# A change to a kernel

A Trainium2 kernel in Tile for eight cores. Each change is traced through the code before it is run; then its result is given, and at the end why.

## The inputs

From the reference program:

~~~python
kernel_name = 'mk_macaron_d1_jaxref_r8_3621d6'
_drawn_inputs = setup_float32
def setup_float32(seed: int=0):
    np.random.seed(seed)
    _w = jnp.asarray
    def _L0_attn_setup():
        import jax, jax.numpy as jnp
        import numpy as np
        B, N, DE, H, DH = (2, 128, 128, 16, 64)
        DK = H * DH
        MIN_EXP = -30.0
        EPS = 0.0001
        key = jax.random.key(0)
        ks = jax.random.split(key, 8)
        def g(i, shape, sc=1.0):
            return jax.random.normal(ks[i], shape, jnp.float32) * sc
        freqs = 10000.0 ** (-np.arange(DH // 2, dtype=np.float64) / (DH // 2))
        omega = jnp.asarray(np.tile(freqs[None, :], (H, 1)), jnp.float32)
        return {'x': g(0, (B, N, DE)), 'Wq': g(1, (DE, 2 * DK), 1.0 / np.sqrt(DE)), 'Wk': g(2, (DE, 2 * DK), 1.0 / np.sqrt(DE)), 'Wv': g(3, (DE, 2 * DK), 1.0 / np.sqrt(DE)), 'Wo': g(4, (2 * DK, DE), 1.0 / np.sqrt(2 * DK)), 'omega': omega, 'mu_raw': g(5, (H,)) - 2.0, 'sigma_raw': g(6, (H,)), 'eta_raw': jnp.ones((H,), jnp.float32), 'gamma_raw': jnp.ones((H,), jnp.float32), 'tau': jnp.ones((H,), jnp.float32), 'nu_raw': jnp.ones((H,), jnp.float32) * 4.0}
    _L0_attn_in = _L0_attn_setup()
    def _L0_ffn_setup():
        import jax, jax.numpy as jnp
        import numpy as np
        B, S, D = (4, 256, 128)
        E, K = (8, 2)
        H = 176
        key = jax.random.key(0)
        kx, kr, k1, k2, k3 = jax.random.split(key, 5)
        s = 0.02
        return {'x': jax.random.normal(kx, (B, S, D), dtype=jnp.float32), 'w_router': jax.random.normal(kr, (E, D), dtype=jnp.float32) * s, 'w1': jax.random.normal(k1, (E, D, H), dtype=jnp.float32) * s, 'w2': jax.random.normal(k2, (E, H, D), dtype=jnp.float32) * s, 'w3': jax.random.normal(k3, (E, D, H), dtype=jnp.float32) * s}
    _L0_ffn_in = _L0_ffn_setup()
    _d = {'L0_attn_x': _L0_attn_in['x'], 'L0_attn_Wq': _L0_attn_in['Wq'], 'L0_attn_Wk': _L0_attn_in['Wk'], 'L0_attn_Wv': _L0_attn_in['Wv'], 'L0_attn_Wo': _L0_attn_in['Wo'], 'L0_attn_omega': _L0_attn_in['omega'], 'L0_attn_mu_raw': _L0_attn_in['mu_raw'], 'L0_attn_sigma_raw': _L0_attn_in['sigma_raw'], 'L0_attn_eta_raw': _L0_attn_in['eta_raw'], 'L0_attn_gamma_raw': _L0_attn_in['gamma_raw'], 'L0_attn_tau': _L0_attn_in['tau'], 'L0_attn_nu_raw': _L0_attn_in['nu_raw'], 'L0_ffn_w_router': _L0_ffn_in['w_router'], 'L0_ffn_w1': _L0_ffn_in['w1'], 'L0_ffn_w2': _L0_ffn_in['w2'], 'L0_ffn_w3': _L0_ffn_in['w3']}
    _x0 = _d['L0_attn_x']
    _d['L0_attn_x'] = jax.random.normal(jax.random.fold_in(jax.random.key(0), 1), (8, 512, 128), dtype=_x0.dtype)
    del _x0
    return _d
def setup_float32(seed=0):
    import zlib
    import numpy as np
    out = dict(_drawn_inputs(seed))
    spreads = {'L0_attn_eta_raw': (1.0, 0.6),
     'L0_attn_gamma_raw': (1.0, 0.6),
     'L0_attn_tau': (1.0, 0.2),
     'L0_attn_nu_raw': (4.0, 0.6)}
    factors = {'L0_ffn_w_router': 8.0, 'L0_ffn_w1': 8.0, 'L0_ffn_w2': 8.0, 'L0_ffn_w3': 8.0}
    for name, (base, spread) in spreads.items():
        noise = np.random.default_rng([zlib.crc32(name.encode()), seed]).standard_normal(out[name].shape)
        drawn = base * np.exp(spread * noise) if base else spread * noise
        out[name] = jnp.asarray(drawn.astype(out[name].dtype))
    for name, factor in factors.items():
        out[name] = (out[name] * factor).astype(out[name].dtype)
    return out
def setup_inputs():
    return {k: jnp.asarray(v).astype(jnp.bfloat16) for k, v in setup_float32(0).items()}
~~~

## The kernel

This version passes the check below. Lines that stand in the diff are not repeated here, as marked.

~~~python
import math
import concourse.bass as bass
import concourse.tile as tile
from concourse import mybir
A = mybir.ActivationFunctionType
O = mybir.AluOpType
F32, BF, F32R, I32 = mybir.dt.float32, mybir.dt.bfloat16, mybir.dt.float32r, mybir.dt.int32
GROUPS = [list(range(8))]
C8 = ("core_a", "core_b", "hbm")
NG = 4
MAGIC = 12582912.0
TWO_PI = 2.0 * math.pi
PI_HI = 6.28125
PI_LO = TWO_PI - PI_HI
def input_shard_spec():
    spec = {"L0_attn_x": (None, C8, None), "L0_attn_omega": (C8, None)}
    for n in ("mu_raw", "sigma_raw", "eta_raw", "gamma_raw", "tau", "nu_raw"):
        spec["L0_attn_" + n] = (C8,)
    return spec
def kernel(tc, ins, outs):
    nc = tc.nc
    V, S, P, T = nc.vector, nc.scalar, nc.gpsimd, nc.tensor
# ... lines 23 to 32 stand in the diff
        pm = es.enter_context(tc.tile_pool(name="pm", bufs=2, space=bass.MemoryType.PSUM))
        py = es.enter_context(tc.tile_pool(name="py", bufs=1, space=bass.MemoryType.PSUM))
        def mmt(shape, dtype=F32, name="mm"):
            return pm.tile(shape, dtype, name=name, tag="mm")
        xb = cst.tile([128, NG, 128], BF, name="xb")
        xflat = x[:, :, :].rearrange("(g b) f d -> (b f) g d", g=NG)
        for g in range(NG):
# ... lines 40 to 51 stand in the diff
        w1 = cst.tile([128, 8, 176], BF, name="w1")
# ... lines 53 to 59 stand in the diff
        wkk = cst.tile([128, 2, 128], BF, name="wkk")
        wv = cst.tile([128, 2, 128], BF, name="wv")
        wo = cst.tile([128, 2, 128], BF, name="wo")
        for t, n in ((wq, "Wq"), (wkk, "Wk"), (wv, "Wv")):
            nc.sync.dma_start(out=t[:], in_=ins["L0_attn_" + n][:, :].rearrange("d (c k) -> d c k", c=2)[:, :, bass.ds(pid * 128, 128)])
        nc.sync.dma_start(out=wo[:], in_=ins["L0_attn_Wo"][:, :].rearrange("(c k) d -> k c d", c=2)[bass.ds(pid * 128, 128), :, :])
        identf = cst.tile([128, 128], F32, name="identf")
        identb = cst.tile([128, 128], BF, name="identb")
        P.memset(identf[:], 0.0)
        P.affine_select(out=identf[:], in_=identf[:], pattern=[[-1, 128]], compare_op=O.not_equal, fill=1.0, base=0, channel_multiplier=1)
        V.tensor_copy(identb[:], identf[:])
        mask = cst.tile([128, 128], F32, name="mask")
        P.memset(mask[:], 0.0)
        P.affine_select(out=mask[:], in_=mask[:], pattern=[[-1, 128]], compare_op=O.is_ge, fill=-1e20, base=0, channel_multiplier=1)
        sel = cst.tile([128, 2, 2], BF, name="sel")
        V.memset(sel[:], 0.0)
# ... lines 76 to 91 stand in the diff
        S.activation(em[:], pf[:, 0, :], A.Exp, scale=-1.0)
        V.tensor_scalar(em[:], em[:], 1.0, None, O.add)
        mu = cst.tile([128, 2], F32, name="mu")
        V.reciprocal(mu[:], em[:])
        V.tensor_scalar(mu[:], mu[:], 1e-4, None, O.add)
        sp = cst.tile([128, 4, 2], F32, name="sp")
        ab = cst.tile([128, 4, 2], F32, name="ab")
        S.activation(ab[:], pf[:, 1:5, :], A.Abs)
        S.activation(ab[:], ab[:], A.Exp, scale=-1.0)
        S.activation(ab[:], ab[:], A.Ln, bias=1.0)
        V.scalar_tensor_tensor(out=sp[:], in0=pf[:, 1:5, :], scalar=0.0, in1=ab[:], op0=O.max, op1=O.add)
        rmu = cst.tile([128, 2], F32, name="rmu")
        V.reciprocal(rmu[:], mu[:])
        nA = cst.tile([128, 2], F32, name="nA")
        V.scalar_tensor_tensor(out=nA[:], in0=sp[:, 0, :], scalar=-0.5, in1=rmu[:], op0=O.mult, op1=O.mult)
        AB = cst.tile([128, 2], F32, name="AB")
        V.tensor_tensor(out=AB[:], in0=sp[:, 1, :], in1=sp[:, 2, :], op=O.add)
        V.tensor_tensor(out=AB[:], in0=AB[:], in1=nA[:], op=O.subtract)
        nlnu = cst.tile([128, 2], F32, name="nlnu")
        S.activation(nlnu[:], sp[:, 3, :], A.Ln)
        V.tensor_scalar(nlnu[:], nlnu[:], -1.0, None, O.mult)
        coef = cst.tile([128, 2], F32, name="coef")
        V.tensor_scalar(coef[:], sp[:, 3, :], 64.0, -0.5, O.add, O.mult)
        V.tensor_tensor(out=coef[:], in0=coef[:], in1=pf[:, 5, :], op=O.mult)
        cz = cst.tile([128, 2], F32, name="cz")
        V.tensor_scalar(cz[:], coef[:], 0.0, -1e-12, O.is_equal, O.mult)
        V.tensor_tensor(out=coef[:], in0=coef[:], in1=cz[:], op=O.add)
        rc = cst.tile([128, 2], F32, name="rc")
        V.reciprocal(rc[:], coef[:])
        rc32 = cst.tile([128, 2], F32, name="rc32")
        V.tensor_scalar(rc32[:], rc[:], -32.0, None, O.mult)
        nmu = cst.tile([128, 2], F32, name="nmu")
        V.tensor_scalar(nmu[:], mu[:], -1.0, None, O.mult)
# ... lines 125 to 134 stand in the diff
            e2 = wk1.tile([128, 512], F32, name="e2")
            S.activation(e2[:], cl[:, 0, :], A.Exp, scale=2.0)
            lv = wk1.tile([128, 512], F32, name="lv")
            S.activation(lv[:], e2[:], A.Ln, scale=nA[:, hs], bias=AB[:, hs])
# ... lines 139 to 254 stand in the diff
                for j, (w, scl) in enumerate(((wq, 1.0), (wkk, -2.0))):
                    p1 = mmt([128, 512])
                    T.matmul(p1[:], w[:, c, :], xt)
                    S.activation(QK[:, c, j, :], p1[:], A.Copy, scale=scl)
            Vp = wk.tile([128, 4, 256], BF, name="Vp")
            for half in range(2):
                p1 = mmt([128, 512])
                for k in range(2):
                    J = 2 * half + k
                    T.matmul(p1[:, 256 * k : 256 * k + 256], xt[:, 128 * J : 128 * J + 128], M[:])
# ... lines 265 to 270 stand in the diff
                    for c in range(2):
# ... lines 272 to 277 stand in the diff
                    P.tensor_tensor(
                        out=DG[:, h, j, :, :],
                        in0=identf[:].unsqueeze(1).to_broadcast([128, 4, 128]),
# ... lines 281 to 350 stand in the diff
~~~

## The check

Each version is built for the chip and then run in the instruction-level simulator with its race detector on. The run must end, and the outputs must be finite and agree with the reference within bounds. A version can fail by a data race, a semaphore race, a deadlock, NaN or inf, wrong values, a read of memory that it has not written, or a refusal by the build. The simulator fills memory that was never written with NaN and refuses most reads of bytes that still belong to an earlier tile. Tile gives a tile its slot at its first write; tiles of one tag take their slots in the order in which the code first writes them, while other ready work may be reordered; a deadlock over slots is found when the kernel is built.

## Change 1, to the kernel above

~~~diff
--- before.py
+++ after.py
@@ -23,10 +23,13 @@
     out = outs[0]
     x = ins["L0_attn_x"]
     from contextlib import ExitStack
+    ACT = mybir.EngineType.Activation
     with ExitStack() as es:
+        es.enter_context(tc.manual_schedule(engines={ACT, mybir.EngineType.PE}))
         cst = es.enter_context(tc.tile_pool(name="cst", bufs=1))
         wk = es.enter_context(tc.tile_pool(name="wk", bufs=2))
         wk1 = es.enter_context(tc.tile_pool(name="wk1", bufs=1))
+        fw = es.enter_context(tc.tile_pool(name="fw", bufs=1))
         wk3 = es.enter_context(tc.tile_pool(name="wk3", bufs=3))
         px = es.enter_context(tc.tile_pool(name="px", bufs=3, space=bass.MemoryType.PSUM))
         pt = es.enter_context(tc.tile_pool(name="pt", bufs=2, space=bass.MemoryType.PSUM))
@@ -40,12 +43,12 @@
             nc.sync.dma_start(out=xb[:, g, :], in_=x[2 * g : 2 * g + 2, :, :].rearrange("b f d -> (b f) d"))
         prm = cst.tile([128, 6, 2], BF, name="prm")
         for k, n in enumerate(("mu_raw", "sigma_raw", "eta_raw", "gamma_raw", "nu_raw", "tau")):
-            nc.scalar.dma_start(out=prm[:, k, :], in_=ins["L0_attn_" + n][:].unsqueeze(0).to_broadcast([128, 2]))
+            nc.sync.dma_start(out=prm[:, k, :], in_=ins["L0_attn_" + n][:].unsqueeze(0).to_broadcast([128, 2]))
         omb = cst.tile([128, 1], BF, name="omb")
         om_d = ins["L0_attn_omega"]
         for h in range(2):
             for s in range(2):
-                nc.scalar.dma_start(out=omb[64 * h + 32 * s : 64 * h + 32 * s + 32, 0:1], in_=om_d[h, :].unsqueeze(1))
+                nc.sync.dma_start(out=omb[64 * h + 32 * s : 64 * h + 32 * s + 32, 0:1], in_=om_d[h, :].unsqueeze(1))
         wrT_b = cst.tile([128, 8], BF, name="wrT_b")
         wr_b = cst.tile([8, 128], BF, name="wr_b")
         nc.sync.dma_start(out=wr_b[:], in_=ins["L0_ffn_w_router"][:, :])
@@ -53,7 +56,7 @@
         w3 = cst.tile([128, 8, 176], BF, name="w3")
         w2 = cst.tile([128, 11, 128], BF, name="w2")
         nc.sync.dma_start(out=w1[:], in_=ins["L0_ffn_w1"][:, :, :].rearrange("e d h -> d e h"))
-        nc.scalar.dma_start(out=w3[:], in_=ins["L0_ffn_w3"][:, :, :].rearrange("e d h -> d e h"))
+        nc.sync.dma_start(out=w3[:], in_=ins["L0_ffn_w3"][:, :, :].rearrange("e d h -> d e h"))
         nc.sync.dma_start(out=w2[:], in_=ins["L0_ffn_w2"][:, :, :].rearrange("e h d -> (e h) d").rearrange("(c p) d -> p c d", p=128))
         pid = nc.sync.partition_id()
         wq = cst.tile([128, 2, 128], BF, name="wq")
@@ -76,16 +79,140 @@
         for h in range(2):
             V.memset(sel[64 * h : 64 * h + 64, 0, h : h + 1], 1.0)
             V.memset(sel[64 * h : 64 * h + 64, 1, h : h + 1], 0.25)
-        io = cst.tile([128, 3, 512], I32, name="io")
+        io = wk.tile([128, 3, 512], I32, name="io", tag="DG")
         P.iota(io[:, 0, :], pattern=[[-1, 512]], base=384, channel_multiplier=1)
         P.iota(io[:, 1, :], pattern=[[1, 512]], base=0, channel_multiplier=-1)
         P.iota(io[:, 2, :], pattern=[[1, 512]], base=0, channel_multiplier=0)
-        dtf = cst.tile([128, 3, 512], F32, name="dtf")
-        S.activation(dtf[:], io[:], A.Abs)
+        dtf = wk.tile([128, 3, 512], F32, name="dtf", tag="DG")
         ps = mmt([128, 8], BF)
         T.transpose(ps[:], wr_b[:], identb[0:8, 0:8])
         wrT = cst.tile([128, 8], F32, name="wrT")
         V.tensor_copy(wrT[:], ps[:])
+        eps = cst.tile([128, 1], F32, name="eps")
+        V.memset(eps[:], 1e-5)
+        mhalf = cst.tile([128, 1], F32, name="mhalf")
+        V.memset(mhalf[:], -0.5)
+        ebase = cst.tile([128, 8], F32, name="ebase")
+        V.memset(ebase[:], math.e)
+        def layernorm(src, dst):
+            st = wk.tile([128, 6], F32, name="ln_st")
+            mv = wk.tile([128, 2], F32, name="ln_mv")
+            V.bn_stats(out=st[:], in_=src)
+            V.bn_aggr(out=mv[:], in_=st[:])
+            rs = wk.tile([128, 1], F32, name="ln_rs")
+            V.tensor_scalar(rs[:], mv[:, 1:2], 1e-5, None, O.add)
+            P.tensor_tensor(out=rs[:], in0=rs[:], in1=mhalf[:], op=O.pow)
+            V.tensor_scalar(dst, src, mv[:, 0:1], rs[:], O.subtract, O.mult)
+        def ffn_route(src, xdt, pool_exp, tag):
+            xn = wk.tile([128, 128], F32, name="f_xn")
+            layernorm(src, xn[:])
+            pT = mmt([128, 128])
+            T.transpose(pT[:], xn[:], identf[:])
+            xTf = wk.tile([128, 128], F32, name="f_xTf")
+            xTb = fw.tile([128, 128], xdt, name="f_xTb" + tag)
+            V.tensor_copy(xTf[:], pT[:])
+            V.tensor_copy(xTb[:], pT[:])
+            pl = mmt([128, 8])
+            T.matmul(pl[:], xTf[:], wrT[:])
+            lg = wk.tile([128, 8], F32, name="f_lg")
+            V.tensor_copy(lg[:], pl[:])
+            top = wk.tile([128, 8], F32, name="f_top")
+            V.max(top[:], lg[:])
+            ex = wk.tile([128, 8], F32, name="f_ex")
+            sm = wk.tile([128, 1], F32, name="f_sm")
+            if pool_exp:
+                df = wk.tile([128, 8], F32, name="f_df")
+                V.tensor_scalar(df[:], lg[:], top[:, 0:1], None, O.subtract)
+                P.tensor_tensor(out=ex[:], in0=ebase[:], in1=df[:], op=O.pow)
+                V.reduce_sum(out=sm[:], in_=ex[:], axis=mybir.AxisListType.X)
+            else:
+                nm = wk.tile([128, 1], F32, name="f_nm")
+                V.tensor_scalar(nm[:], top[:, 0:1], -1.0, None, O.mult)
+                S.activation(ex[:], lg[:], A.Exp, bias=nm[:], accum_out=sm[:])
+            V.reciprocal(sm[:], sm[:])
+            gt = fw.tile([128, 8], F32, name="f_gt" + tag)
+            V.scalar_tensor_tensor(out=gt[:], in0=lg[:], scalar=top[:, 1:2], in1=ex[:], op0=O.is_ge, op1=O.mult)
+            V.tensor_scalar(gt[:], gt[:], sm[:], 0.5, O.mult, O.mult)
+            return xTb, gt
+        def ffn_experts(src, xTb, gt, wa, wb, dst):
+            hg = wk.tile([128, 1408], BF, name="f_hg")
+            for c in range(4):
+                pg = mmt([128, 352])
+                T.matmul(pg[:], xTb[:], wa[:, 2 * c : 2 * c + 2, :].rearrange("p e h -> p (e h)"))
+                sg = wk.tile([128, 352], F32, name="f_sg")
+                S.activation(sg[:], pg[:], A.Silu)
+                pu = mmt([128, 352])
+                T.matmul(pu[:], xTb[:], wb[:, 2 * c : 2 * c + 2, :].rearrange("p e h -> p (e h)"))
+                for e in range(2):
+                    V.scalar_tensor_tensor(
+                        out=hg[:, 352 * c + 176 * e : 352 * c + 176 * e + 176],
+                        in0=pu[:, 176 * e : 176 * e + 176],
+                        scalar=gt[:, 2 * c + e : 2 * c + e + 1],
+                        in1=sg[:, 176 * e : 176 * e + 176],
+                        op0=O.mult,
+                        op1=O.mult,
+                    )
+            hT = wk.tile([128, 11, 128], BF, name="f_hT")
+            for lo, hi in ((0, 8), (8, 11)):
+                ph = mmt([128, 128 * (hi - lo)], BF)
+                for c in range(lo, hi):
+                    T.transpose(ph[:, 128 * (c - lo) : 128 * (c - lo) + 128], hg[:, 128 * c : 128 * c + 128], identb[:])
+                V.tensor_copy(hT[:, lo:hi, :].rearrange("p c t -> p (c t)"), ph[:])
+            po = mmt([128, 128])
+            for c in range(11):
+                T.matmul(po[:], hT[:, c, :], w2[:, c, :], start=(c == 0), stop=(c == 10))
+            V.tensor_tensor(out=dst, in0=po[:], in1=src, op=O.add)
+        def exchange(dst, src, **pat):
+            with tc.collective(replica_groups=GROUPS, shared_outs=[dst], sems=1) as cc:
+                inc = cc.remote_dma_broadcast_einops(dst, src, remote_sem=cc.sems[0], **pat)
+                cc.wait_inc(cc.sems[0], inc, acquire=[dst])
+        w1r = cst.tile([128, 8, 176], F32R, name="w1r")
+        w3r = cst.tile([128, 8, 176], F32R, name="w3r")
+        S.copy(w1r[:], w1[:])
+        S.copy(w3r[:], w3[:])
+        x1 = cst.tile([128, NG, 128], F32, name="x1")
+        xT = [cst.tile([128, 2, 8, 64], BF, name=f"xT{g}") for g in range(NG)]
+        S.preload_act_table_set("natural_log_exp_and_others")
+        routed = [ffn_route(xb[:, g, :], F32R, False, str(g)) for g in range(NG)]
+        S.preload_act_table_set("silu_and_others")
+        for g in range(NG):
+            ffn_experts(xb[:, g, :], *routed[g], w1r, w3r, x1[:, g, :])
+            xn = wk.tile([128, 128], BF, name="a_xn")
+            layernorm(x1[:, g, :], xn[:])
+            pT = mmt([128, 128], BF)
+            T.transpose(pT[:], xn[:], identb[:])
+            mine = wk.tile([128, 2, 64], BF, name="a_mine")
+            V.tensor_copy(mine[:].rearrange("p b f -> p (b f)"), pT[:])
+            exchange(xT[g][:], mine[:], repeat="R p b f -> S p b R f")
+        S.activation(dtf[:], io[:], A.Abs)
+        M = cst.tile([128, 256], BF, name="M")
+        psv = mmt([128, 256], BF)
+        for c in range(2):
+            T.transpose(psv[:, 128 * c : 128 * c + 128], wv[:, c, :], identb[:])
+        wvT = cst.tile([128, 2, 128], BF, name="wvT")
+        V.tensor_copy(wvT[:].rearrange("p c d -> p (c d)"), psv[:])
+        psM = [mmt([128, 128]) for _ in range(2)]
+        for h in range(2):
+            r = slice(64 * h, 64 * h + 64)
+            for c in range(2):
+                T.matmul(psM[h][:], wvT[r, c, :], wo[r, c, :], start=(c == 0), stop=(c == 1))
+            V.tensor_copy(M[:, 128 * h : 128 * h + 128], psM[h][:])
+        om = cst.tile([128, 1], F32, name="om")
+        V.tensor_copy(om[:], omb[:])
+        for h in range(2):
+            V.tensor_scalar(om[64 * h + 32 : 64 * h + 64, :], om[64 * h + 32 : 64 * h + 64, :], -1.0, None, O.mult)
+        CS = cst.tile([128, 2, 512], BF, name="CS")
+        ang = wk1.tile([128, 2, 512], F32, name="ang", tag="M1")
+        rn = wk1.tile([128, 2, 512], F32, name="rn", tag="M2")
+        V.tensor_scalar(ang[:, 1, :], dtf[:, 2, :], om[:], None, O.mult)
+        V.tensor_scalar(ang[:, 0, :], dtf[:, 2, :], om[:], math.pi / 2, O.mult, O.add)
+        V.tensor_scalar(rn[:], ang[:], 1.0 / TWO_PI, MAGIC, O.mult, O.add)
+        V.tensor_scalar(rn[:], rn[:], -MAGIC, None, O.add)
+        V.scalar_tensor_tensor(out=ang[:], in0=rn[:], scalar=-PI_HI, in1=ang[:], op0=O.mult, op1=O.add)
+        V.scalar_tensor_tensor(out=ang[:], in0=rn[:], scalar=-PI_LO, in1=ang[:], op0=O.mult, op1=O.add)
+        V.tensor_scalar(ang[:], ang[:], 3.1415925, -3.1415925, O.min, O.max)
+        S.activation(CS[:], ang[:], A.Sin)
+        S.preload_act_table_set("natural_log_exp_and_others")
         pf = cst.tile([128, 6, 2], F32, name="pf")
         V.tensor_copy(pf[:], prm[:])
         em = cst.tile([128, 2], F32, name="em")
@@ -125,10 +252,11 @@
         EK = cst.tile([128, 2, 512], F32R, name="EK")
         EI = cst.tile([128, 2, 512], F32R, name="EI")
         RT = cst.tile([128, 2, 512], F32, name="RT")
+        RA = cst.tile([128, 2, 512], F32, name="RA")
         TT = cst.tile([128, 2, 512], F32, name="TT")
         for h in range(2):
             hs = slice(h, h + 1)
-            cl = wk1.tile([128, 2, 512], F32, name="cl")
+            cl = wk1.tile([128, 2, 512], F32, name="cl", tag="SQ")
             V.tensor_scalar(cl[:], dtf[:, 0:2, :], nmu[:, hs], -30.0, O.mult, O.max)
             S.activation(EK[:, h, :], cl[:, 1, :], A.Exp)
             S.activation(EI[:, h, :], cl[:, 0, :], A.Exp, scale=-1.0)
@@ -139,116 +267,12 @@
             V.tensor_tensor(out=e2[:], in0=cl[:, 0, :], in1=lv[:], op=O.subtract)
             S.activation(RT[:, h, :], e2[:], A.Exp, bias=nlnu[:, hs])
             V.tensor_scalar(TT[:, h, :], lv[:], rc32[:, hs], None, O.mult)
+            V.tensor_copy(RA[:, h, 0:128], RT[:, h, 384:512])
+            V.tensor_copy(RA[:, h, 128:512], RT[:, h, 128:512])
             V.scalar_tensor_tensor(out=TT[:, h, 384:512], in0=mask[:], scalar=rc[:, hs], in1=TT[:, h, 384:512], op0=O.mult, op1=O.add)
-        om = cst.tile([128, 1], F32, name="om")
-        V.tensor_copy(om[:], omb[:])
-        for h in range(2):
-            V.tensor_scalar(om[64 * h + 32 : 64 * h + 64, :], om[64 * h + 32 : 64 * h + 64, :], -1.0, None, O.mult)
-        CS = cst.tile([128, 2, 512], BF, name="CS")
-        ang = cst.tile([128, 2, 512], F32, name="ang")
-        rn = cst.tile([128, 2, 512], F32, name="rn")
-        V.tensor_scalar(ang[:, 1, :], dtf[:, 2, :], om[:], None, O.mult)
-        V.tensor_scalar(ang[:, 0, :], dtf[:, 2, :], om[:], math.pi / 2, O.mult, O.add)
-        V.tensor_scalar(rn[:], ang[:], 1.0 / TWO_PI, MAGIC, O.mult, O.add)
-        V.tensor_scalar(rn[:], rn[:], -MAGIC, None, O.add)
-        V.scalar_tensor_tensor(out=ang[:], in0=rn[:], scalar=-PI_HI, in1=ang[:], op0=O.mult, op1=O.add)
-        V.scalar_tensor_tensor(out=ang[:], in0=rn[:], scalar=-PI_LO, in1=ang[:], op0=O.mult, op1=O.add)
-        V.tensor_scalar(ang[:], ang[:], 3.1415925, -3.1415925, O.min, O.max)
-        S.activation(CS[:], ang[:], A.Sin)
-        M = cst.tile([128, 256], BF, name="M")
-        psv = mmt([128, 256], BF)
-        for c in range(2):
-            T.transpose(psv[:, 128 * c : 128 * c + 128], wv[:, c, :], identb[:])
-        wvT = cst.tile([128, 2, 128], BF, name="wvT")
-        V.tensor_copy(wvT[:].rearrange("p c d -> p (c d)"), psv[:])
-        psM = [mmt([128, 128]) for _ in range(2)]
-        for h in range(2):
-            r = slice(64 * h, 64 * h + 64)
-            for c in range(2):
-                T.matmul(psM[h][:], wvT[r, c, :], wo[r, c, :], start=(c == 0), stop=(c == 1))
-            V.tensor_copy(M[:, 128 * h : 128 * h + 128], psM[h][:])
-        eps = cst.tile([128, 1], F32, name="eps")
-        V.memset(eps[:], 1e-5)
-        mhalf = cst.tile([128, 1], F32, name="mhalf")
-        V.memset(mhalf[:], -0.5)
-        def layernorm(src, dst):
-            st = wk.tile([128, 6], F32, name="ln_st")
-            mv = wk.tile([128, 2], F32, name="ln_mv")
-            V.bn_stats(out=st[:], in_=src)
-            V.bn_aggr(out=mv[:], in_=st[:])
-            rs = wk.tile([128, 1], F32, name="ln_rs")
-            V.tensor_scalar(rs[:], mv[:, 1:2], 1e-5, None, O.add)
-            P.tensor_tensor(out=rs[:], in0=rs[:], in1=mhalf[:], op=O.pow)
-            V.tensor_scalar(dst, src, mv[:, 0:1], rs[:], O.subtract, O.mult)
-        def ffn(src, dst):
-            xn = wk.tile([128, 128], F32, name="f_xn")
-            layernorm(src, xn[:])
-            pT = mmt([128, 128])
-            T.transpose(pT[:], xn[:], identf[:])
-            xTf = wk.tile([128, 128], F32, name="f_xTf")
-            xTb = wk.tile([128, 128], BF, name="f_xTb")
-            S.copy(xTf[:], pT[:])
-            V.tensor_copy(xTb[:], pT[:])
-            pl = mmt([128, 8])
-            T.matmul(pl[:], xTf[:], wrT[:])
-            lg = wk.tile([128, 8], F32, name="f_lg")
-            V.tensor_copy(lg[:], pl[:])
-            top = wk.tile([128, 8], F32, name="f_top")
-            V.max(top[:], lg[:])
-            nm = wk.tile([128, 1], F32, name="f_nm")
-            V.tensor_scalar(nm[:], top[:, 0:1], -1.0, None, O.mult)
-            ex = wk.tile([128, 8], F32, name="f_ex")
-            sm = wk.tile([128, 1], F32, name="f_sm")
-            S.activation(ex[:], lg[:], A.Exp, bias=nm[:], accum_out=sm[:])
-            V.reciprocal(sm[:], sm[:])
-            gt = wk.tile([128, 8], F32, name="f_gt")
-            V.scalar_tensor_tensor(out=gt[:], in0=lg[:], scalar=top[:, 1:2], in1=ex[:], op0=O.is_ge, op1=O.mult)
-            V.tensor_scalar(gt[:], gt[:], sm[:], 0.5, O.mult, O.mult)
-            hg = wk.tile([128, 1408], BF, name="f_hg")
-            for c in range(4):
-                pg = mmt([128, 352])
-                T.matmul(pg[:], xTb[:], w1[:, 2 * c : 2 * c + 2, :].rearrange("p e h -> p (e h)"))
-                sg = wk.tile([128, 352], BF, name="f_sg")
-                S.activation(sg[:], pg[:], A.Silu)
-                pu = mmt([128, 352])
-                T.matmul(pu[:], xTb[:], w3[:, 2 * c : 2 * c + 2, :].rearrange("p e h -> p (e h)"))
-                for e in range(2):
-                    V.scalar_tensor_tensor(
-                        out=hg[:, 352 * c + 176 * e : 352 * c + 176 * e + 176],
-                        in0=pu[:, 176 * e : 176 * e + 176],
-                        scalar=gt[:, 2 * c + e : 2 * c + e + 1],
-                        in1=sg[:, 176 * e : 176 * e + 176],
-                        op0=O.mult,
-                        op1=O.mult,
-                    )
-            hT = wk.tile([128, 11, 128], BF, name="f_hT")
-            for lo, hi in ((0, 8), (8, 11)):
-                ph = mmt([128, 128 * (hi - lo)], BF)
-                for c in range(lo, hi):
-                    T.transpose(ph[:, 128 * (c - lo) : 128 * (c - lo) + 128], hg[:, 128 * c : 128 * c + 128], identb[:])
-                V.tensor_copy(hT[:, lo:hi, :].rearrange("p c t -> p (c t)"), ph[:])
-            po = mmt([128, 128])
-            for c in range(11):
-                T.matmul(po[:], hT[:, c, :], w2[:, c, :], start=(c == 0), stop=(c == 10))
-            V.tensor_tensor(out=dst, in0=po[:], in1=src, op=O.add)
-        def exchange(dst, src, **pat):
-            with tc.collective(replica_groups=GROUPS, shared_outs=[dst], sems=1) as cc:
-                inc = cc.remote_dma_broadcast_einops(dst, src, remote_sem=cc.sems[0], **pat)
-                cc.wait_inc(cc.sems[0], inc, acquire=[dst])
-        x1 = cst.tile([128, NG, 128], F32, name="x1")
-        xT = [cst.tile([128, 2, 8, 64], BF, name=f"xT{g}") for g in range(NG)]
-        for g in range(NG):
-            xf = wk.tile([128, 128], F32, name="xf")
-            V.tensor_copy(xf[:], xb[:, g, :])
-            ffn(xf[:], x1[:, g, :])
-            xn = wk.tile([128, 128], BF, name="a_xn")
-            layernorm(x1[:, g, :], xn[:])
-            pT = mmt([128, 128], BF)
-            T.transpose(pT[:], xn[:], identb[:])
-            mine = wk.tile([128, 2, 64], BF, name="a_mine")
-            V.tensor_copy(mine[:].rearrange("p b f -> p (b f)"), pT[:])
-            exchange(xT[g][:], mine[:], repeat="R p b f -> S p b R f")
-        def attention(b, ysrc):
+        prepped = {}
+        OFF = [0, 1024, 128, 512]
+        def prep_a(b):
             xt = xT[b // 2][:, b % 2, :, :].rearrange("p r f -> p (r f)")
             QK = wk.tile([128, 2, 2, 512], BF, name="QK")
             for c in range(2):
@@ -265,6 +289,9 @@
                 S.copy(Vp[:, 2 * half : 2 * half + 2, :].rearrange("p j m -> p (j m)"), p1[:])
             SQ = wk1.tile([128, 2, 2, 512], BF, name="SQ")
             P.tensor_tensor(out=SQ[:], in0=QK[:], in1=QK[:], op=O.mult)
+            prepped[b] = [QK, Vp, SQ]
+        def prep_b(b):
+            QK, Vp, SQ = prepped[b]
             pn = mmt([128, 2, 4, 2])
             for j in range(2):
                 for I in range(4):
@@ -272,6 +299,14 @@
                         T.matmul(pn[:, j, I, :], SQ[:, c, j, 128 * I : 128 * I + 128], sel[:, j, :], start=(c == 0), stop=(c == 1))
             nrm = wk.tile([128, 2, 4, 2], F32, name="nrm")
             V.tensor_copy(nrm[:], pn[:])
+            M1 = wk1.tile([128, 2, 2, 512], BF, name="M1")
+            M2 = wk1.tile([128, 2, 2, 512], BF, name="M2")
+            RO = wk.tile([128, 2, 2, 512], BF, name="RO")
+            f4 = "p c j t -> p (c j) t"
+            V.tensor_tensor(out=M1[:].rearrange(f4), in0=QK[:].rearrange(f4), in1=CS[:, 0, :].unsqueeze(1).to_broadcast([128, 4, 512]), op=O.mult)
+            V.tensor_tensor(out=M2[:].rearrange(f4), in0=QK[:].rearrange(f4), in1=CS[:, 1, :].unsqueeze(1).to_broadcast([128, 4, 512]), op=O.mult)
+            V.tensor_tensor(out=RO[:, 0], in0=M1[:, 0], in1=M2[:, 1], op=O.subtract)
+            V.tensor_tensor(out=RO[:, 1], in0=M1[:, 1], in1=M2[:, 0], op=O.add)
             DG = wk.tile([128, 2, 2, 4, 128], F32R, name="DG")
             for h in range(2):
                 for j in range(2):
@@ -281,70 +316,116 @@
                         in1=nrm[:, j, :, h].unsqueeze(2).to_broadcast([128, 4, 128]),
                         op=O.mult,
                     )
-            M1 = wk1.tile([128, 2, 2, 512], BF, name="M1")
-            M2 = wk1.tile([128, 2, 2, 512], BF, name="M2")
-            RO = wk.tile([128, 2, 2, 512], BF, name="RO")
-            f4 = "p c j t -> p (c j) t"
-            V.tensor_tensor(out=M1[:].rearrange(f4), in0=QK[:].rearrange(f4), in1=CS[:, 0, :].unsqueeze(1).to_broadcast([128, 4, 512]), op=O.mult)
-            V.tensor_tensor(out=M2[:].rearrange(f4), in0=QK[:].rearrange(f4), in1=CS[:, 1, :].unsqueeze(1).to_broadcast([128, 4, 512]), op=O.mult)
-            V.tensor_tensor(out=RO[:, 0], in0=M1[:, 0], in1=M2[:, 1], op=O.subtract)
-            V.tensor_tensor(out=RO[:, 1], in0=M1[:, 1], in1=M2[:, 0], op=O.add)
-            yp = py.tile([128, 512], F32, name="yp")
-            for h in range(2):
-                hp = slice(64 * h, 64 * h + 64)
-                off = [0, 128, 384, 768]
-                L = wk.tile([128, 1280], F32, name="L")
-                banks = [px.tile([128, 512], F32, name="xp", tag="xp") for _ in range(3)]
-                place = [(0, 0), (0, 128), (1, 0), (2, 0)]
-                for I in range(4):
+            prepped[b] = (RO, Vp, DG)
+        st = {}
+        ysrc = [cst.tile([128, 2, 8, 64], BF, name=f"ysrc{g}") for g in range(NG)]
+        yrcv = [cst.tile([128, 8, 2, 64], BF, name=f"yrcv{g}") for g in range(NG)]
+        def scores(u):
+            b, h = divmod(u, 2)
+            RO, Vp, DG = prepped[b]
+            hp = slice(64 * h, 64 * h + 64)
+            L = wk.tile([128, 1280], F32, name="L")
+            for rows, o0 in (((0, 2), 0), ((3,), 512), ((1,), 1024)):
+                bk = px.tile([128, 512], F32, name="xp", tag="xp")
+                w = 0
+                for I in rows:
                     n = 128 * (I + 1)
-                    bk, o = place[I]
-                    X = banks[bk][:, o : o + n]
+                    X = bk[:, w : w + n]
+                    w += n
                     T.matmul(X, DG[:, h, 0, I, :], EI[:, h, 512 - n : 512], start=True, stop=False, skip_group_check=True)
                     for c in range(2):
                         T.matmul(X, RO[hp, c, 0, 128 * I : 128 * I + 128], RO[hp, c, 1, 0:n], start=False, stop=False, skip_group_check=True)
                     for J in range(I + 1):
                         d = I - J
                         T.matmul(X[:, 128 * J : 128 * J + 128], EK[:, h, 128 * d : 128 * d + 128], DG[:, h, 1, J, :], start=False, stop=(J == I), skip_group_check=True)
-                    V.scalar_tensor_tensor(out=L[:, off[I] : off[I] + n], in0=X, scalar=0.0, in1=RT[:, h, 512 - n : 512], op0=O.max, op1=O.mult)
-                S.activation(L[:], L[:], A.Ln, bias=1.0)
-                mx = wk.tile([128, 4], F32, name="mx")
-                G = wk.tile([128, 1280], F32, name="G")
-                for I in range(4):
-                    n = 128 * (I + 1)
-                    V.tensor_tensor_reduce(out=G[:, off[I] : off[I] + n], in0=L[:, off[I] : off[I] + n], in1=TT[:, h, 512 - n : 512], scale=coef[:, h : h + 1], scalar=-3.0e38, op0=O.add, op1=O.max, accum_out=mx[:, I : I + 1])
-                V.tensor_scalar(mx[:], mx[:], -1.0, None, O.mult)
-                Pb = wk.tile([128, 1280], BF, name="Pb")
-                sm = wk.tile([128, 4], F32, name="sm")
-                for I in range(4):
-                    n = 128 * (I + 1)
-                    S.activation(Pb[:, off[I] : off[I] + n], G[:, off[I] : off[I] + n], A.Exp, bias=mx[:, I : I + 1], accum_out=sm[:, I : I + 1])
-                V.reciprocal(sm[:], sm[:])
-                DR = wk.tile([128, 4, 128], BF, name="DR")
-                P.tensor_tensor(out=DR[:], in0=identf[:].unsqueeze(1).to_broadcast([128, 4, 128]), in1=sm[:].unsqueeze(2).to_broadcast([128, 4, 128]), op=O.mult)
-                for J in range(4):
-                    n = 512 - 128 * J
-                    pp = pt.tile([128, 512], F32, name="pp", tag="pp")
+                tab = RA[:, h, :] if len(rows) == 2 else RT[:, h, 512 - w : 512]
+                V.scalar_tensor_tensor(out=L[:, o0 : o0 + w], in0=bk[:, 0:w], scalar=0.0, in1=tab, op0=O.max, op1=O.mult)
+            st[u] = L
+        def logs(u):
+            S.activation(st[u][:], st[u][:], A.Ln, bias=1.0)
+        def soft(u):
+            b, h = divmod(u, 2)
+            L = st[u]
+            mx = wk.tile([128, 4], F32, name="mx")
+            G = wk.tile([128, 1280], F32, name="G")
+            for I in (3, 2, 1, 0):
+                n = 128 * (I + 1)
+                sl = slice(OFF[I], OFF[I] + n)
+                V.tensor_tensor_reduce(out=G[:, sl], in0=L[:, sl], in1=TT[:, h, 512 - n : 512], scale=coef[:, h : h + 1], scalar=-3.0e38, op0=O.add, op1=O.max, accum_out=mx[:, I : I + 1])
+            V.tensor_scalar(mx[:], mx[:], -1.0, None, O.mult)
+            Pb = wk.tile([128, 1280], BF, name="Pb")
+            sm = wk.tile([128, 4], F32, name="sm")
+            for I in (3, 2, 1, 0):
+                n = 128 * (I + 1)
+                sl = slice(OFF[I], OFF[I] + n)
+                S.activation(Pb[:, sl], G[:, sl], A.Exp, bias=mx[:, I : I + 1], accum_out=sm[:, I : I + 1])
+            V.reciprocal(sm[:], sm[:])
+            DR = wk.tile([128, 4, 128], BF, name="DR")
+            P.tensor_tensor(out=DR[:], in0=identf[:].unsqueeze(1).to_broadcast([128, 4, 128]), in1=sm[:].unsqueeze(2).to_broadcast([128, 4, 128]), op=O.mult)
+            st[u] = (Pb, DR)
+        yps = {}
+        def values(u):
+            b, h = divmod(u, 2)
+            Vp = prepped[b][1]
+            Pb, DR = st.pop(u)
+            if h == 0:
+                yps[b] = py.tile([128, 512], F32, name="yp")
+            yp = yps[b]
+            PTs = {}
+            for Js in ((0,), (1, 3), (2,)):
+                pp = pt.tile([128, 512], F32, name="pp", tag="pp")
+                PT = wk3.tile([128, 512], BF, name="PT")
+                w = 0
+                for J in Js:
+                    PTs[J] = PT[:, w : w + 512 - 128 * J]
                     for I in range(J, 4):
-                        T.matmul(pp[:, 128 * (I - J) : 128 * (I - J) + 128], Pb[:, off[I] + 128 * J : off[I] + 128 * J + 128], DR[:, I, :])
-                    PT = wk3.tile([128, 512], BF, name="PT")
-                    S.copy(PT[:, 0:n], pp[:, 0:n])
-                    T.matmul(yp[:, 128 * J : 512], Vp[:, J, 128 * h : 128 * h + 128], PT[:, 0:n], start=(h == 0 and J == 0), stop=(h == 1 and J == 3), skip_group_check=True)
-            V.tensor_copy(ysrc, yp[:])
-        for g in range(NG):
-            ysrc = cst.tile([128, 2, 8, 64], BF, name=f"ysrc{g}")
-            yrcv = cst.tile([128, 8, 2, 64], BF, name=f"yrcv{g}")
-            for bb in range(2):
-                attention(2 * g + bb, ysrc[:, bb, :, :].rearrange("p r f -> p (r f)"))
-            exchange(yrcv[:], ysrc[:], rearrange="R p b S f -> S p R b f")
+                        T.matmul(pp[:, w : w + 128], Pb[:, OFF[I] + 128 * J : OFF[I] + 128 * J + 128], DR[:, I, :])
+                        w += 128
+                S.copy(PT[:, 0:w], pp[:, 0:w])
+                for J in Js:
+                    T.matmul(yp[:, 128 * J : 512], Vp[:, J, 128 * h : 128 * h + 128], PTs[J], start=(h == 0 and J == 0), stop=(h == 1 and J == 2), skip_group_check=True)
+            if h == 1:
+                g, bb = divmod(b, 2)
+                V.tensor_copy(ysrc[g][:, bb, :, :].rearrange("p r f -> p (r f)"), yp[:])
+                if bb == 1:
+                    exchange(yrcv[g][:], ysrc[g][:], rearrange="R p b S f -> S p R b f")
+        x2 = cst.tile([128, NG, 128], F32, name="x2")
+        routed2 = {}
+        def second_route(g):
             pr = mmt([128, 128])
             for r in range(8):
-                T.matmul(pr[:], yrcv[:, r].rearrange("p b f -> p (b f)"), identb[:], start=(r == 0), stop=(r == 7))
-            x2 = wk.tile([128, 128], F32, name="x2")
-            V.tensor_tensor(out=x2[:], in0=pr[:], in1=x1[:, g, :], op=O.add)
+                T.matmul(pr[:], yrcv[g][:, r].rearrange("p b f -> p (b f)"), identb[:], start=(r == 0), stop=(r == 7))
+            V.tensor_tensor(out=x2[:, g, :], in0=pr[:], in1=x1[:, g, :], op=O.add)
+            routed2[g] = ffn_route(x2[:, g, :], BF, True, str(g))
+        def second_experts(g):
             ob = wk.tile([128, 128], BF, name="ob")
-            ffn(x2[:], ob[:])
+            ffn_experts(x2[:, g, :], *routed2[g], w1, w3, ob[:])
             og = cst.tile([128, 8, 128], BF, name=f"og{g}")
             exchange(og[:], ob[:], repeat="R p f -> S p R f")
             for bb in range(2):
                 nc.sync.dma_start(out=out[2 * g + bb, :, :].rearrange("(r f) d -> f r d", f=64), in_=og[64 * bb : 64 * bb + 64, :, :])
+        NU = 16
+        prep_a(0)
+        prep_b(0)
+        for u in range(NU + 2):
+            if u < NU:
+                scores(u)
+            if u >= 2:
+                values(u - 2)
+            if u < NU:
+                logs(u)
+            if 1 <= u <= NU:
+                soft(u - 1)
+            nb = u // 2 + 1
+            if nb < 8:
+                if u % 2 == 0:
+                    prep_a(nb)
+                else:
+                    prep_b(nb)
+            if u >= 6 and u % 4 == 3 and u < NU + 1:
+                second_route((u - 7) // 4)
+        S.preload_act_table_set("silu_and_others")
+        for g in range(3):
+            second_experts(g)
+        second_route(3)
+        second_experts(3)
~~~

### Trace

1. Hunks in order.
 - Head: `manual_schedule` over ACT and PE; new pool `fw`, bufs=1.
 - `prm`, `omb` and `w3` loads move from `nc.scalar` to `nc.sync`.
 - `io` and `dtf` move to `wk`, tag "DG". The FFN splits into `ffn_route` (`f_xTb`+g and `f_gt`+g in `fw`) and `ffn_experts`. `w1r`, `w3r` in F32R are added. `M`, `om` and `CS` are built later, with `ang` and `rn` on tags "M1" and "M2".
 - `RA` is added; `cl` takes tag "SQ".
 - `attention` splits into `prep_a`, `prep_b`, `scores`, `logs`, `soft` and `values`, run by a loop over u = 0..17. Score rows share `xp` banks as (0,2), (3), (1).
 - Second FFN: routes at u = 7, 11, 15, the last one after the loop.

2. PSUM: `px` 3 + `pt` 2 + `pm` 2 + `py` 1 = 8 banks. Rows (0,2) take 128+384 = 512 columns, row 3 takes 512, row 1 takes 256: each within a 2 KiB bank. For `pp`, J=0 takes 512, J=(1,3) takes 384+128, J=2 takes 256. These fit.

3. SBUF: `cst` loses 20480 bytes (`io`, `dtf`, `ang`, `rn`) and `wk1` loses `cl`, 4096. Added are 11264 (`w1r`, `w3r`), 4096 (`RA`), 2048 (`x2`), about 2.1 KiB in `fw` and 1408 for the wider `f_sg`. Use shrinks.

4. Do the L offsets match their tables? `OFF = [0, 1024, 128, 512]`: rows (0,2) write L[0:512], row 0 at 0 and row 2 at 128. `RA[0:128]` is RT[384:512], row 0's table; `RA[128:512]` is RT[128:512], row 2's with n=384. Row 3 uses RT[0:512] at 512, row 1 RT[256:512] at 1024. All agree.

5. Does row 2's `start=True` spoil row 0 in the same bank? The Trainium skill's PSUM page says `first_mm` clears bits over the bank and keeps data. Row 0's group has finished by then, and PE matmuls complete in order, so its sums stay. In `yp`, the first write is J=0 over 512 columns and the last is now J=2, which carries `stop`. Sound.

6. Shared tags. Tag "DG": `io`, `dtf`, then DG(0) and DG(1). `io` is last read by the Abs activation; `dtf` by the h=1 `cl` line; both precede DG(0). `ang` ends at the Sin and `rn` ahead of it, both before M1(0) and M2(0). `cl` for h=0 and h=1 precedes SQ(0). No cycle there.

7. Second FFN: `f_xTb0` is first F32R, read by `ffn_experts` in the first phase, and rewritten in BF at u=7, long after. `values(4g+3)` runs at u = 4g+5 and issues exchange g, so routes at 7, 11, 15 follow u = 5, 9, 13; the fourth follows u = 17. Order holds. `ebase` is memset before the pool `pow`, and GpSimd operands here are in SBUF.

8. Slots of the split attention tiles, `wk` having bufs=2. QK(b) is read in `prep_a(b)` and `prep_b(b)`. QK(2) is written at u=2, after `prep_b(0)`: free. RO(0) and DG(0) are last read by `scores(1)` at u=1; RO(2) and DG(2) come from `prep_b(2)` at u=3: free.

9. Does Vp have the same margin? `Vp = wk.tile([128, 4, 256], BF, name="Vp")` has two slots. Readers: `T.matmul(yp[:, 128 * J : 512], Vp[:, J, ...], PTs[J], ...)` in `values(2b)` and `values(2b+1)`.
 - Vp(0): written before the loop, slot 0.
 - Vp(1): `prep_a(1)` at u=0, slot 1.
 - Vp(2): `nb = u // 2 + 1` gives `prep_a(2)` at u=2. It needs slot 0.
 - `if u >= 2: values(u - 2)`: `values(0)` runs at u=2 and `values(1)` at u=3. `values(1)` has b=0, h=1 and `Vp = prepped[b][1]`, so it still reads Vp(0).
 
 So Vp(2) is first written in code order before Vp(0)'s last read.

10. Could the reads at u=3 go ahead while that write waits? The first write is `S.copy(Vp[:, 2 * half : 2 * half + 2, :]..., p1[:])` on ACT. The reading matmul needs its `PT`, written by `S.copy(PT[:, 0:w], pp[:, 0:w])`, also on ACT, inside `values(1)` at u=3. The head line puts ACT and PE under `manual_schedule`, which reads as code order for these engines. ACT order is then: ... Vp(2) copy at u=2, ... PT copies of `values(1)` at u=3. In that fixed order a waiting Vp copy blocks the PT copies behind it.

11. The cycle: Vp(2) copy on ACT waits for Vp(0)'s release; release waits for `values(1)`'s yp matmuls on PE; those wait for `PT`; `PT`'s copy sits behind the Vp(2) copy on ACT. PE adds no way out: its matmuls into `yp` for u=1 need those PT tiles, too. Nothing breaks the ring. It repeats for every later even b, and for odd b: `prep_a(3)` at u=4 against `values(3)` at u=5.

12. Was the old code free of it? `attention` ran a whole b, both h, before the next Vp was written, so Vp(0) finished long before Vp(2). The split created the overlap, with three Vp lives (0, 1 and 2) at u=2 over two slots.

13. Remaining: `L`, `G`, `Pb` and `DR` of two slots. L(2) is written by `scores(2)` at u=2, after `soft(0)` at u=1 read L(0). Pb(2) and DR(2) come from `soft(2)` at u=3, after `values(0)` at u=2. Each closes. `yp` of b=1 begins in `values(2)` at u=4, after the copy of b=0 at u=3.

14. Weighing: data paths, offsets and banks check out. The Vp ring occurs on every schedule that keeps ACT in code order, and slot deadlocks are found at the build, ahead of any numbers. The forecast is a deadlock, the one doubt being whether `manual_schedule` holds code order so strictly.

Verdict before the run: it deadlocks (chance of passing: 6 in 100).

### Result

The version deadlocked.

~~~text
concourse.bass_interp.DeadlockException: Deadlock detected!
Tile Vp_1018 (needed by I-1022, InstTensorCopy from kernel.py::289) is waiting for a slot of tag 'Vp' (without tag= or offset=, a tile's tag is its name) of pool 'wk' (bufs=2); all of that tag's slots are held by Vp_762, Vp_847.
If the tiles on a line above must be live at the same time, raise bufs= for their tag or give some of them another tag.
Core 0, ins I-1026, InstTensorCopy from kernel.py::289 deadlocked waiting for instruction I-1022, InstTensorCopy from kernel.py::289 to start in instruction I-1026
Core 0, ins I-1064, InstTensorCopy from kernel.py::384 deadlocked waiting for instruction I-1026, InstTensorCopy from kernel.py::289 to start in instruction I-1064
Core 0, ins I-1065, InstMatmult from kernel.py::386 deadlocked waiting for instruction I-1064, InstTensorCopy from kernel.py::384 to complete in instruction I-1065
Core 0, ins I-1068, InstMatmult from kernel.py::382 deadlocked waiting for instruction I-1065, InstMatmult from kernel.py::386 to start in instruction I-1068
Core 0, ins I-1069, InstMatmult from kernel.py::382 deadlocked waiting for instruction I-1068, InstMatmult from kernel.py::382 to start in instruction I-1069
Core 0, ins I-1070, InstMatmult from kernel.py::382 deadlocked waiting for instruction I-1068, InstMatmult from kernel.py::382 to start in instruction I-1070
Core 0, ins I-1071, InstMatmult from kernel.py::382 deadlocked waiting for instruction I-1068, InstMatmult fro
~~~

## Trying a fix

Step 11 found this ring: Vp_1018 is Vp(2), held out by Vp_762 and Vp_847; I-1022 and I-1026 (line 289) are its copies, I-1064 (384) the PT copy, I-1065 (386) the yp matmul. The message is cut afterwards. Three slots are needed; `wk3` has them.

~~~diff
--- before.py
+++ after.py
@@ -281,5 +281,5 @@
                     T.matmul(p1[:], w[:, c, :], xt)
                     S.activation(QK[:, c, j, :], p1[:], A.Copy, scale=scl)
-            Vp = wk.tile([128, 4, 256], BF, name="Vp")
+            Vp = wk3.tile([128, 4, 256], BF, name="Vp")
             for half in range(2):
                 p1 = mmt([128, 512])
~~~

Vp(b) is last read at u = 2b+3 and Vp(b+3) is first written at u = 2b+4, so three slots close every ring, for odd b too. The third costs 2048 bytes per partition, less than the change saved. RO, DG, L, Pb and DR recount cleanly with two slots. What remains is a fault hidden behind the deadlock, in the numbers or the second FFN, which seems unlikely. Chance of passing: 88 in 100.

The patched version passed the check.

The run bears out that the third `Vp` slot removes the deadlock and that no second fault was hidden behind it for the check; the patched version was not run on a chip. The patch cures the fault. It keeps all of the change's overlap and gives up 2048 bytes of SBUF per partition. Another place to mend is the loop, where `prep_a(nb)` could follow the last `values` that reads the old slot, with less overlap.

## Why change 1 failed

The deciding rule is the check's: a tile takes its slot at its first write, and a tag has only bufs slots, so a new `Vp` waits until an old one has had its last read. Before the change, one `attention` call issued the reads of both heads before the next call wrote a `Vp`, so in code order two slots were always enough.

On a chip. The build stops while the instructions are being ordered, so no program exists and nothing reaches a chip.

The trace in hindsight. Steps 9 to 11 decided it, and they hold. Step 10 took `manual_schedule` as code order; the "start" waits in the message settle that doubt.

Step 3 holds in "`cst` loses 20480 bytes (`io`, `dtf`, `ang`, `rn`)": `io` and `dtf` are 6144 bytes each and `ang` and `rn` 4096 each. "Use shrinks" rightly leaves out the `cst` tiles `ysrc` and `yrcv`, which stood in the old loop too under the same per-group names. The patched version spends 2048 of the bytes saved.

To carry over. When a loop body is split into software-pipelined stages, count for each rotating tag how many tiles are live between the first write of a new one and the last read of the oldest, and compare with bufs=, above all where an engine is held to code order.
